# A change to a kernel

A Trainium2 kernel in raw Bass. Each change is traced through the code before it is run; then its result is given, and at the end why.

## The inputs

From the reference program:

~~~python
kernel_name = 'mk_gnn_preln_d4_gnn_r32_0d3510'
~~~

The reference program's inputs, by name, type and shape:

~~~text
x: float32 [3125, 128]
src: int32 [103125]
dst: int32 [103125]
edge_attr_16: float32 [103125, 16]
edge_weight: float32 [103125]
L0_gnn_W: float32 [128, 128]
L0_gnn_b: float32 [128]
L1_gnn_Wq: float32 [4, 128, 32]
L1_gnn_Wk: float32 [4, 128, 32]
L1_gnn_Wv: float32 [4, 128, 32]
L2_gnn_W_self: float32 [2, 128, 128]
L2_gnn_b_self: float32 [2, 128]
L2_gnn_W_neigh: float32 [2, 128, 128]
L2_gnn_b_neigh: float32 [2, 128]
L2_gnn_layer_bias: float32 [2, 128]
L2_gnn_W_agg: float32 [128, 128]
L2_gnn_b_agg: float32 [128]
L3_gnn_W: float32 [128, 128]
L3_gnn_edge_w: float32 [16, 128]
L3_gnn_b: float32 [128]
~~~

## The kernel

This version passes the check below. Parts that the changes do not touch are left out, as marked.

~~~python
from contextlib import ExitStack
from itertools import count
import concourse.bass as bass
from concourse import mybir
from concourse.alu_op_type import AluOpType as ALU
F32 = mybir.dt.float32
BF16 = mybir.dt.bfloat16
I32 = mybir.dt.int32
ACT = mybir.ActivationFunctionType
AX = mybir.AxisListType
N = 3125
E = 103125
D = 128
P = 125
TILES = N // P
WIN = 5
WINDOWS = N // WIN
WPT = P // WIN
# ... lines 19 to 33 left out
HEADS, HID = 4, 32
# ... lines 35 to 40 left out
COLS = 20
# ... lines 42 to 64 left out
def chained(eng, sem, start=0):
    done = [start]
    def link(ins):
        done[0] += 1
        ins.then_inc(sem, 1)
        eng.wait_ge(sem, done[0])
# ... lines 71 to 78 left out
def start_rows(eng, out, in_, done):
    eng.dma_start(out[0:EVEN], in_[0:EVEN]).then_inc(done, 16)
    eng.dma_start(out[EVEN:P], in_[EVEN:P]).then_inc(done, 16)
# ... lines 82 to 89 left out
def layer_norm(nc, dve, link, X, norm, var_ready, std_ready, inv_ready):
    stats, mv, rstd, lift = norm
    for s, (a, b) in enumerate(NORM_PARTS):
# ... lines 93 to 102 left out
def scale_rows(nc, act, X, H, norm, var_ready, std_ready, inv_ready, h_ready):
    stats, mv, rstd, lift = norm
    for s, (a, b) in enumerate(NORM_PARTS):
# ... lines 106 to 113 left out
def window_starts(nc, T, starts, X, ident, ones, iota, iota_tile, irregular, sort):
    JOINT, PIECES = 4, 9
    WIDE = TILES + 1
    PADDED = (CHUNKS + JOINT - 1) // JOINT * JOINT
    SIDE = JOINT * WIDE
    assert PADDED % (JOINT * PIECES) == 0 and WPT == TILES
    used = []
    with ExitStack() as c:
# ... lines 122 to 142 left out
        before = e(nc.sbuf_tensor(unique("before"), [TILES, TILES], F32))
        pairs = e(nc.sbuf_tensor(unique("pairs"), [SIDE, SIDE], F32))
# ... lines 145 to 147 left out
        first = e(nc.sbuf_tensor(unique("first"), [TILES, WPT], F32))
# ... lines 149 to 176 left out
        def vector(dve):
# ... lines 178 to 188 left out
            blocks = ident[0:SIDE, 0:SIDE].rearrange("p (j h) -> p j h", h=WIDE)
            link(nc.vector.tensor_reduce(fold[:], blocks.rearrange("p j h -> p h j"), axis=AX.X, op=ALU.add))
            link(nc.vector.tensor_reduce(same[:], blocks, axis=AX.X, op=ALU.add))
# ... lines 192 to 224 left out
            link(nc.vector.tensor_tensor(first[:], upto[:], hist[:], ALU.subtract))
            link(nc.vector.tensor_scalar(first[:], first[:], off_ps[:, 0:1], float(E - SEEN), ALU.add, ALU.min))
            link(nc.vector.tensor_copy(first_i[:], first[:]))
            marks["starts"] = count[0]
            link(nc.vector.tensor_scalar(end[:], upto[:], off_ps[:, 0:1], None, ALU.add))
            link(nc.vector.scalar_tensor_tensor(over[:], first[:], 1.0, end[:], ALU.mult, ALU.subtract))
# ... lines 231 to 237 left out
        def _(pe):
# ... lines 239 to 252 left out
            for k, n in enumerate((P, EGROUPS // EG, TILES)):
# ... lines 254 to 256 left out
        def _(sp):
# ... lines 258 to 260 left out
            with nc.allow_non_contiguous_dma(reason="an edge a row, and two of every edge group"):
# ... lines 262 to 265 left out
            with nc.allow_non_contiguous_dma(reason="runs of twenty edges, and one destination of every block"):
# ... lines 267 to 299 left out
def place_batches(nc, T, pool, sort, slots, first, end):
    fetch_batch(nc, T, sort, first)
    for b in range(first, end):
# ... lines 303 to 311 left out
def fetch_weights(sp, T, W, raw, parts, raw_in, rest_in):
    sources = (T["L0_gnn_W"], T["L2_gnn_W_self"][0], T["L2_gnn_W_self"][1], T["L2_gnn_W_neigh"][0],
               T["L2_gnn_W_neigh"][1], T["L2_gnn_W_agg"])
    for k, w in enumerate(sources):
        sp.dma_start(raw[:, k, :], w).then_inc(raw_in, 16)
    for k, name in enumerate(("Wq", "Wk", "Wv")):
# ... lines 318 to 321 left out
    for k, b in enumerate(rows):
        sp.dma_start(parts[0:1, 2 * k:2 * k + 2, :], b.rearrange("(o l) d -> o l d", o=1)).then_inc(rest_in, 16)
    for k, name in enumerate(("L0_gnn_b", "L2_gnn_b_agg", "L3_gnn_b")):
# ... lines 325 to 328 left out
        ins = nc.tensor.transpose(flipped[:, k // 4, (k % 4) * D:(k % 4 + 1) * D], raw[:, k, :], ident[:])
    ins.then_inc(turned, 1)
def keep_weights(nc, dve, W, parts, flipped, rest_in, turned, moved):
    dve.wait_ge(turned, 1)
    for k, name in enumerate(TURNED):
# ... lines 334 to 338 left out
def edge_slots(nc, T, W, starts, X, H, norm, ident, keys, w_parts, w_last16, w_last, steps, gathered, ones, irregular, sort, slots,
# ... lines 340 to 342 left out
    with ExitStack() as c:
# ... lines 344 to 346 left out
        rows = e(nc.sbuf_tensor(unique("rows"), [P, BLOCKS, KINDS - 1, SEEN], I32))
# ... lines 348 to 376 left out
        HALF = COLS // 2
# ... lines 378 to 384 left out
        nothing = e(nc.sbuf_tensor(unique("nothing"), [FULL, LISTS * SLOT], F32))
# ... lines 386 to 416 left out
        def _(pool):
# ... lines 418 to 433 left out
            for b in range(BLOCKS):
                for k, name in enumerate(("src", "dst", "edge_weight")):
# ... lines 436 to 441 left out
        def _(dve):
# ... lines 443 to 457 left out
            for b in range(SORT_BLOCKS):
                for k in range(2):
                    first, n = k * HALF, COLS - k * HALF
                    ins = nc.vector.tensor_tensor(alike[k][:, b].rearrange("p d (c e) -> p d c e", e=2),
                                                  list_of2[:, b, first:first + HALF].unsqueeze(2).broadcast_to([P, HALF, n // 2, 2]),
                                                  list_of[:, b, first:].rearrange("p (c e) -> p c e", e=2).unsqueeze(1)
# ... lines 464 to 553 left out
        def _(act):
            scale_rows(nc, act, X, H, norm, var_ready, std_ready, inv_ready, h_ready)
            for b in range(BLOCKS):
                for h in range(2):
                    act.wait_ge(turn_done, 2 * b + h + 1)
                    for k, out in enumerate((src_f, dst_in, weight)):
                        out = out[:].rearrange("p (w h) -> p h w", h=2)[:, h, b * P:(b + 1) * P]
                        nc.scalar.copy(out, turned[:, h, k * P:(k + 1) * P]).then_inc(copied, 1)
# ... lines 562 to 564 left out
            for k in range(2):
                if k:
                    act.wait_ge(rest_ready, 1)
                nc.scalar.copy(w_last16[:, :, k], tenth).then_inc(rounded, 1)
                nc.scalar.copy(w_parts[:, :, k], twice).then_inc(rounded, 1)
    return used
def adjacency(nc, T, counts, logs, weightsT, ident, keys, w_parts, w_last, steps, out_degree, in_parts, sort, slots, used_before):
    G = 2 * GRP
    ROUNDS = (TILES + 3) // 4
    after = [[0, 1], [2, 3], [4], [5], [6]]
# ... lines 575 to 579 left out
    with ExitStack() as c:
# ... lines 581 to 596 left out
        weighed = sem("pairs_weighed")
# ... lines 598 to 613 left out
        def known(t):
            return isinstance(t, int)
        def has(t):
            return not known(t) or t >= 0
# ... lines 618 to 642 left out
        def _(dve):
# ... lines 644 to 651 left out
            def tile(t, u):
                for q in range(NGRP):
                    b = (NGRP * u + q) % 2
                    if has(t - 1):
# ... lines 656 to 659 left out
                    if has(t - 1) or q >= 2:
# ... lines 661 to 663 left out
                    nc.vector.tensor_tensor(pair_weight[:, b, :, 0:WEIGHED].rearrange("p k g (a e) -> p k g a e", e=2),
                                            pair.unsqueeze(1).broadcast_to([P, 3, WEIGHED, FULL // 2, 2]),
                                            twice(w_parts, 3, WEIGHED, t, q).rearrange("p (k g) a e -> p k g a e", k=3),
                                            ALU.mult).then_inc(weighed, 1)
                    for back, p in DROPS[q]:
                        if has(t - back):
# ... lines 670 to 678 left out
        def _(pe):
# ... lines 680 to 695 left out
            def tile(t, u):
                for q in range(NGRP):
# ... lines 698 to 704 left out
                    pe.wait_ge(weighed, t * NGRP + (q + 1))
# ... lines 706 to 713 left out
                    if q == 0 and has(t - 2):
                        ins = sum_degrees(t - 2, u, b)
                    ins.then_inc(grouped, 1)
                    if has(t - 1):
# ... lines 718 to 725 left out
        def _(act):
# ... lines 727 to 729 left out
            def keep_degrees(t, b):
                nc.scalar.copy(row_of(degree_parts, t), built[b][0:P, SPARE:SPARE + TILES]).then_inc(summed, 1)
            def copy_round(t, u, r):
# ... lines 733 to 740 left out
                for p, (first, end) in enumerate(PIECES):
                    if r == first and has(t - 2):
                        act.wait_ge(log_stored[p][u], (t - u) * 16)
                nc.scalar.activation(log[:, u, here], flipped[0:P, b, 0:n], ACT.Ln, bias=tiny[:]).then_inc(straight, 1)
            def scale_last_pair(t, u, q):
                b = (NGRP * u + q) % 2
                act.wait_ge(made, t * NGRP + (q + 1))
                if has(t - 1) or q >= 2:
# ... lines 749 to 752 left out
            def tile(t, u):
                scale_last_pair(t, u, 0)
                act.wait_ge(free, t + 1)
                for q in range(NGRP):
# ... lines 757 to 762 left out
                    for c, out in enumerate((cT, wT)):
                        o = out[:, u, 0:N].rearrange("p (a w k) -> p w a k", w=WPT, k=WIN)[:, q * GRP:(q + 1) * GRP]
                        if c == 0 and q == 0 and has(t - 2):
                            keep_degrees(t - 2, b)
                        nc.scalar.copy(o, seen[:, :, c]).then_inc(copied, 1)
                    if has(t - 1):
# ... lines 769 to 777 left out
        def _(sp):
# ... lines 779 to 796 left out
            def tile(t, u):
                if has(t - 2):
                    turned_landed(t - 2, u)
                if has(t - 1):
                    landed(t - 1, 1 - u)
                for back, p in order:
                    if has(t - back):
# ... lines 804 to 806 left out
                if has(t - 1):
# ... lines 808 to 813 left out
            for p, (first, end) in enumerate(PIECES):
# ... lines 815 to 823 left out
def general_adjacency(nc, T, counts, logs, weightsT, iota, iota_tile, out_degree, in_parts):
# ... lines 825 to 827 left out
    with ExitStack() as c:
# ... lines 829 to 863 left out
        with nc.Fori(0, TILES) as t:
            with nc.Fori(0, TILES) as a:
                with nc.Block() as block:
# ... lines 867 to 899 left out
                    def _(pe):
                        def step(k, first=False, last=False):
                            pe.wait_ge(made, k * 2 + 4)
                            for j in range(STEP):
                                edge = dict(start=first and j == 0, stop=last and j == STEP - 1)
# ... lines 905 to 907 left out
                        step(0, first=True)
# ... lines 909 to 917 left out
                    def _(sp):
                        sp.wait_ge(copied, 1)
                        sp.wait_ge(logged, 2)
                        with nc.allow_non_contiguous_dma(reason="a block of a wider array"):
                            for k, out in enumerate((logs, weightsT, counts)):
# ... lines 923 to 947 left out
def move_tiles(nc, act, XT, flipped, turned, moved, before):
    for r, a0, n in quads():
        act.wait_ge(turned, before + r + 1)
        nc.scalar.copy(XT[:, a0 * P:(a0 + n) * P], flipped[:, r % 2, 0:n * P]).then_inc(moved, 1)
def gcn_layer(nc, T, counts, X, H, W, ones, out_degree, sort, slots, used_before):
    BUFS = 5
    own = []
    with ExitStack() as c:
# ... lines 956 to 987 left out
        def _(act):
# ... lines 989 to 991 left out
            for k in range(7):
                n = min(512, N - 512 * k)
                if k % 2:
                    nc.scalar.copy(aggT[:, 512 * k:512 * k + n], agg[:, k, 0:n]).then_inc(agg_moved, 1)
# ... lines 996 to 1021 left out
        def _(pe):
            pe.sem_inc(used, BUFS)
            nc.tensor.matmul(last[:, 0:D], ones[0:1, 0:P], W["bias"][0:1, 0, :], start=True, stop=True).then_inc(bias_done, 1)
            def turn(i, first=False, last_turn=False):
                for u in range(BUFS):
                    pe.wait_ge(scaled_done, i * BUFS + (u + 1))
                    pe.wait_ge(loaded[u], i * 32 + 32)
                    for k in range(7):
                        n = min(512, N - 512 * k)
                        ins = nc.tensor.matmul(agg[:, k, 0:n], scaled[:, u, :], block_in[:, u, 512 * k:512 * k + n],
                                               start=(first and u == 0), stop=(last_turn and u == BUFS - 1))
                    ins.then_inc(used, 1)
            turn(0, first=True)
# ... lines 1035 to 1046 left out
def regular_gcn_layer(nc, T, counts, X, H, W, ones, out_degree, sort, slots, used_before):
    BUFS = 5
    own = []
    with ExitStack() as c:
# ... lines 1051 to 1085 left out
        def _(act):
# ... lines 1087 to 1089 left out
            for k in range(7):
                n = min(512, N - 512 * k)
                if k % 2:
                    nc.scalar.copy(aggT[:, 512 * k:512 * k + n], agg[:, k, 0:n]).then_inc(agg_moved, 1)
# ... lines 1094 to 1127 left out
        def _(pe):
            pe.sem_inc(used, BUFS)
            nc.tensor.matmul(last[:, 0:D], ones[0:1, 0:P], W["bias"][0:1, 0, :], start=True, stop=True).then_inc(bias_done, 1)
            def turn(i, first=False, last_turn=False):
                for u in range(BUFS):
                    pe.wait_ge(scaled_done, i * (5 * BUFS) + 5 * (u + 1))
                    pe.wait_ge(loaded[u], i * 32 + 32)
                    for j in range(3):
                        for k in range(7):
                            n = min(512, N - 512 * k)
                            ins = nc.tensor.matmul(agg[:, k, 0:n], parts[:, u, j, :], block_in[:, u, 512 * k:512 * k + n],
                                                   start=(first and u == 0 and j == 0),
                                                   stop=(last_turn and u == BUFS - 1 and j == 2))
                    ins.then_inc(used, 1)
            turn(0, first=True)
# ... lines 1143 to 1202 left out
def project(nc, HT, W, QT, keysT, V):
# ... lines 1204 to 1207 left out
    with ExitStack() as c:
# ... lines 1209 to 1242 left out
        def _(act):
# ... lines 1244 to 1246 left out
            for r, a0, m in quads():
                if r % 2:
                    act.wait_ge(v_ready, r + 1)
                    act.wait_ge(v_moved, r)
                    nc.scalar.copy(V[:, a0:a0 + m, :].rearrange("p a d -> p (a d)"), out[0:P, 2 + r % 2, 0:m * D]).then_inc(v_moved, 1)
# ... lines 1252 to 1267 left out
def fetch_last_layer(nc, T, sp, last):
    with nc.allow_non_contiguous_dma(reason="runs of five edges, and one destination of every group"):
# ... lines 1270 to 1275 left out
    for half in range(2):
        for k in range(2):
            at = half * SECOND_ROWS + k * SLOT
            sp.dma_start(last["quad_mix"][at:at + EDIM, k, :], T["L3_gnn_edge_w"]).then_inc(last["in"], 16)
LAST_LOADS = 3 + EG + 4 + 1
def attention(nc, T, logs, keysT, X, H, QT, V, ident, last):
    PW = 4 * P
    PIECE = 2 * PW
    PAIR = 2 * HID
    GROUPS = len(quads())
    LAST = GROUPS - 1
    PIECES = [(p, PIECE * p, min(PIECE, N - PIECE * p)) for p in range((N + PIECE - 1) // PIECE)]
    TAIL = PIECES[-1][2]
# ... lines 1289 to 1297 stand in the diff
    with ExitStack() as c:
        e = c.enter_context
        sem = recorded_semaphores(nc, e, used)
        log_in = e(nc.sbuf_tensor(unique("log_in"), [P, N], F32))
        key = e(nc.sbuf_tensor(unique("key"), [D, 2, 2, P], F32))
        extra = e(nc.sbuf_tensor(unique("score"), [P, 2 * HEADS - 1, N], F32))
        rows = [H[:].rearrange("p t d -> p (t d)")[:, 0:N]] + [extra[:, k] for k in range(2 * HEADS - 1)]
        score = [rows[HEADS * u:HEADS * (u + 1)] for u in range(2)]
        one_by_one = {(0, 0)}
        def both_heads(u, first):
            k = HEADS * u + first - 1
            return extra[:, k:k + 2]
        rise = e(nc.sbuf_tensor(unique("rise"), [P, 2, 2 * PIECE], F32))
        weighed = e(nc.sbuf_tensor(unique("weighed"), [P, RING, HEADS, P], F32))
        peaks = e(nc.sbuf_tensor(unique("peaks"), [P, 2, HEADS, 2, len(PIECES)], F32))
        tiny = e(nc.sbuf_tensor(unique("tiny"), [P, 1], F32))
        shift = e(nc.sbuf_tensor(unique("shift"), [P, 2, HEADS], F32))
        total = e(nc.sbuf_tensor(unique("total"), [P, 2, HEADS], F32))
        share = e(nc.sbuf_tensor(unique("share"), [P, HEADS], F32))
        mixed_copy = e(nc.sbuf_tensor(unique("mixed_copy"), [D, P], F32))
        raw = e(nc.psum_tensor(unique("raw"), [P, HEADS, 512], F32))
# ... lines 1319 to 1325 stand in the diff
        tensor_go = sem("tensor_go")
        scored = sem("scored")
        risen = sem("risen")
        summed = sem("logs_added")
        added = sem("rise_added")
        shifted = sem("shifted")
        steepened = sem("peaks_steepened")
        tiny_made = sem("tiny_made")
        totalled = sem("totals_kept_positive")
        exped = sem("exped")
        turned = sem("probs_turned")
        moved_act = sem("moved_by_act")
        moved_dve = sem("moved_by_dve")
        valued = sem("values_summed")
        mix_copied = sem("mix_copied")
        mix_turned = sem("mix_turned")
        norm_steps = sem("norm_steps")
        finished = sem("finished")
        block = e(nc.Block())
        def known(t):
# ... lines 1346 to 1357 stand in the diff
            with eng.Fori(1, TILES // 2) as i:
                body(i * 2, 0)
                body(i * 2 + 1, 1)
            body(TILES - 1, 0)
            body(TILES, 1)
            body(TILES + 1, 0)
        def wait_moved(eng, t, a):
            if a in BY_ACT:
                eng.wait_ge(moved_act, t * len(BY_ACT) + by_act[a + 1])
            else:
                eng.wait_ge(moved_dve, t * (TILES - len(BY_ACT)) + by_dve[a + 1])
        def wait_slot(eng, t, a):
            if a >= RING:
                eng.wait_ge(valued, t * TILES + (a - RING + 1))
            elif not (known(t) and t == 0):
                before = TILES - 1 if a == 0 else TILES - 1 - RING + a
                eng.wait_ge(valued, t * TILES + (before + 1 - TILES))
        @block.sync
        def _(sp):
# ... lines 1377 to 1390 left out
            with nc.allow_non_contiguous_dma(reason="a part of a wider row"):
# ... lines 1392 to 1395 left out
                def tile(t, u):
                    next_logs(t)
                    sp.wait_ge(scored, t * GROUPS + GROUPS)
# ... lines 1399 to 1406 left out
        def _(pe):
            def score_group(t, u, g):
                if g == 0:
                    pe.wait_ge(key_loaded[u], (t - u) * 32 + 64)
                if not (known(t) and t == 0 and g == 0):
                    pe.wait_ge(risen, t * (2 * GROUPS) + 2 * g)
                    pe.wait_ge(summed, t * SUMS + 2 * g)
                pe.sem_inc(tensor_go, 1)
                if g < LAST:
                    for i in range(2):
                        for j in range(2):
                            part = slice(j * PAIR + i * HID, j * PAIR + (i + 1) * HID)
                            ins = nc.tensor.matmul(raw[:, 2 * i + j, 0:PW], key[part, u, g % 2, :], QT[part, PW * g:PW * (g + 1)],
                                                   start=True, stop=True)
                else:
                    for h in range(HEADS):
# ... lines 1423 to 1468 stand in the diff
        def _(act):
# ... lines 1470 to 1479 stand in the diff
                                         raw[:, 2 * half:2 * half + 2, 0:n], ACT.Relu, scale=1.0 / SLOPE - 1.0).then_inc(risen, 1)
            def exp_head(t, u, k):
                h = (2, 3, 0, 1)[k]
                act.wait_ge(added, t * (2 * GROUPS) + (2 * (GROUPS - 1) + k // 2 + 1))
                if k == 0:
                    act.wait_ge(shifted, t + 1)
                    if not (known(t) and t == 0):
                        act.wait_ge(finished, t * 1)
                nc.scalar.activation(score[u][h], score[u][h], ACT.Exp, bias=shift[:, u, h:h + 1],
                                     accum_out=total[:, u, h:h + 1]).then_inc(exped, 1)
            def steepen(t, u):
                act.wait_ge(summed, t * SUMS + SUMS)
                nc.scalar.activation(peaks[:, u, :, 1, :], peaks[:, u, :, 0, :], ACT.Copy, scale=1.0 / SLOPE).then_inc(steepened, 1)
            def keep_positive(t, u):
                act.wait_ge(exped, t * HEADS + HEADS)
                nc.scalar.activation(total[:, u, :], total[:, u, :], ACT.Relu, bias=tiny[:]).then_inc(totalled, 1)
            def move_probs(t, u, a):
                act.wait_ge(turned, t * TILES + (a + 1))
                wait_slot(act, t, a)
                nc.scalar.copy(weighed[:, a % RING].rearrange("p h d -> p (h d)"), probsT[:, a % 3, 0:PW]).then_inc(moved_act, 1)
            def copy_mixed(t):
                act.wait_ge(valued, t * TILES + TILES)
                act.wait_ge(mix_turned, t + 1)
                nc.scalar.copy(mixed_copy[:], mixedT).then_inc(mix_copied, 1)
            def tile(t, u):
                for g in range(GROUPS):
                    if has(t):
# ... lines 1507 to 1525 stand in the diff
        def _(dve):
            def add_logs(t, u, g):
                p, at, w = PIECES[g // 2]
                dve.wait_ge(scored, t * GROUPS + (g + 1))
                dve.wait_ge(log_loaded[p], t * 32 + 32)
                if not (known(t) and t < 2):
                    dve.wait_ge(turned, t * TILES + (min(8 * p + 8, TILES) - 2 * TILES))
                dve.sem_inc(vector_go, 1)
                order = (1, 0) if g < LAST else (2, 3, 0, 1)
                for k in order:
                    if k == 0:
                        dve.wait_ge(risen, t * (2 * GROUPS) + (2 * g + 1))
                        dve.sem_inc(vector_go, 1)
                    if g < LAST:
                        h = 2 * (g % 2) + k
                        halves = lambda x: x[:, at:at + w].rearrange("p (j n) -> p j n", j=2)
                        seen = raw[:, 2 * k:2 * k + 2, 0:PW]
                    else:
                        h = k
                        halves = lambda x: x[:, at:at + w]
                        seen = raw[:, h, 0:w]
                    nc.vector.tensor_tensor_reduce(out=halves(score[u][h]), in0=seen, in1=halves(log_in[:]), scale=1.0, scalar=FLOOR,
                                                   op0=ALU.add, op1=ALU.max, accum_out=peaks[:, u, h, 0, p:p + 1]).then_inc(summed, 1)
            def find_shift(t, u):
                dve.wait_ge(steepened, t + 1)
                if not (known(t) and t < 2):
                    dve.wait_ge(exped, t * HEADS - HEADS)
                nc.vector.tensor_reduce(shift[:, u, :], peaks[:, u].rearrange("p h s n -> p h (s n)"), axis=AX.X, op=ALU.max,
                                        negate=True).then_inc(shifted, 1)
            def move_probs(t, u, a):
                dve.wait_ge(turned, t * TILES + (a + 1))
                wait_slot(dve, t, a)
                nc.vector.tensor_copy(weighed[:, a % RING].rearrange("p h d -> p (h d)"), probsT[:, a % 3, 0:PW]).then_inc(moved_dve, 1)
            def finish(t, u):
                dve.wait_ge(totalled, t + 1)
                nc.vector.reciprocal(share[:], total[:, u, :]).then_inc(norm_steps, 1)
                dve.wait_ge(norm_steps, t + 1)
                dve.wait_ge(mix_turned, t + 2)
                own = row_of(X, t) if not known(t) else X[:, t, :]
                for h in range(HEADS):
                    head = slice(h * HID, (h + 1) * HID)
                    ins = nc.vector.scalar_tensor_tensor(own[:, head], mixed[:, head], share[:, h:h + 1], own[:, head], ALU.mult, ALU.add)
# ... lines 1568 to 1582 stand in the diff
            dve.sem_inc(finished, 1)
            all_tiles(dve, tile)
        @block.gpsimd
        def _(pool):
            def tile(t, u):
                for g in range(GROUPS):
# ... lines 1589 to 1596 stand in the diff
                            h = 2 * (g % 2) + 1 - k
                            nc.gpsimd.tensor_tensor(score[u][h][:, here], score[u][h][:, here],
                                                    rise[:, b, PIECE * (1 - k):PIECE * (2 - k)], ALU.add).then_inc(added, 1)
                            continue
                        pool.wait_ge(summed, t * SUMS + (2 * g + 2 * k + 2))
                        risen_pair = rise[:, b, TAIL * first:TAIL * (first + 2)].rearrange("p (k n) -> p k n", k=2)
                        if (u, first) in one_by_one:
                            nc.gpsimd.tensor_tensor(score[u][first][:, here], score[u][first][:, here], risen_pair[:, 0], ALU.add)
                            nc.gpsimd.tensor_tensor(score[u][first + 1][:, here], score[u][first + 1][:, here], risen_pair[:, 1],
                                                    ALU.add).then_inc(added, 1)
                        else:
                            pair = both_heads(u, first)[:, :, here]
                            nc.gpsimd.tensor_tensor(pair, pair, risen_pair, ALU.add).then_inc(added, 1)
# ... lines 1610 to 1630 left out
def fetch_weight_slice(sp, weightsT, ring, loaded, chunk, first, n):
# ... lines 1632 to 1634 left out
    start_rows(sp, ring[:, slot, 0:n, :], weightsT[first:first + n, :, cols].rearrange("t p c -> p t c"), loaded[slot])
def weighted_layers(nc, T, weightsT, ring, loaded, X, H, HT, Z, W, ones, per_node, ident, sort, slots):
# ... lines 1637 to 1639 left out
    half = len(order[0])
# ... lines 1641 to 1643 left out
    for G, (step, t0, n) in enumerate(groups):
        mine = [(step, t, min(2, t0 + n - t)) for t in range(t0, t0 + n, 2)]
        pairs_of.append(range(len(pairs), len(pairs) + len(mine)))
        pairs += mine
    pairs_in_step = len(pairs) // 2
    place = [{t: k for k, (s, t, m) in enumerate(pairs) if s == step} for step in range(2)]
    with ExitStack() as c:
# ... lines 1651 to 1654 left out
        mixed = e(nc.sbuf_tensor(unique("mixed"), [P, 2, D], F32))
# ... lines 1656 to 1671 left out
        added = e(nc.semaphore(unique("rows_added")))
# ... lines 1673 to 1677 left out
        def _(sp):
            with nc.allow_non_contiguous_dma(reason="some columns of some tiles"):
                for G, (step, t0, n) in enumerate(groups):
                    if G < 2 or step == 1 and G - half < kept:
# ... lines 1682 to 1687 left out
        def _(act):
            for k, (step, t, m) in enumerate(pairs):
                act.wait_ge(turned, k + 1)
                nc.scalar.copy(HT[:, t * P:(t + m) * P], flipped[:, k % 2, 0:m * P]).then_inc(moved, 1)
        @block.vector
        def _(dve):
            link = chained(dve, row_steps)
            def total_group(G):
                step, t0, n = groups[G]
                dve.wait_ge(chunk_used, per * (G + 1))
                if step:
                    dve.wait_ge(moved, max(place[0][t] for t in range(t0, t0 + n, 2)) + 1)
                nc.vector.tensor_tensor(total[:, G % 2, 0:n * P], agg[:, G % 2, 0:n * P], HT[:, t0 * P:(t0 + n) * P],
                                        ALU.add).then_inc(totalled, 1)
            def make_rows(k):
# ... lines 1703 to 1707 left out
                for i in range(m):
                    ins = nc.vector.scalar_tensor_tensor(mixed[:, i, :], lin[:, k % 2, i, 0:D], per_node[:, t + i:t + i + 1],
                                                         self_part[:, i, :], ALU.mult, ALU.add)
                link(ins)
                nc.vector.scalar_tensor_tensor(into[:, t:t + m, :], mixed[:, 0:m, :], SLOPE, mixed[:, 0:m, :], ALU.mult,
                                               ALU.max).then_inc(rows_done, 1)
            def add_output(k):
                step, t, m = pairs[k]
                dve.wait_ge(multiplied, k - pairs_in_step + 1)
                nc.vector.tensor_tensor(X[:, t:t + m, :], X[:, t:t + m, :], out[:, 0:m, :], ALU.add).then_inc(added, 1)
# ... lines 1718 to 1730 left out
        def _(pe):
            for i, at in enumerate((3, 4, 1)):
                ins = nc.tensor.matmul(bias_ps[:, i, :], ones[0:1, 0:P], W["bias"][0:1, at, :], start=True, stop=True)
            ins.then_inc(bias_done, 1)
            def sum_slice(G, j):
# ... lines 1736 to 1741 left out
                if not (step and G - half < kept):
                    before = sum(1 for x in range(slot, chunk + 1, SLOTS2) if not half * per <= x < (half + kept) * per)
                    pe.wait_ge(loaded[slot], 32 * before)
                if step and G == half:
                    last = max(k for k, (s, t, m) in enumerate(pairs[:pairs_in_step])
# ... lines 1747 to 1777 left out
            def multiply_output(G):
                for k in pairs_of[G]:
                    step, t, m = pairs[k]
                    pe.wait_ge(moved, k + 1)
                    if k > pairs_in_step:
                        pe.wait_ge(added, k - pairs_in_step)
# ... lines 1784 to 1787 left out
            for G in range(len(groups) + 1):
                for j in range(per):
                    if G < len(groups):
                        sum_slice(G, j)
                    if G:
                        if j == 0:
                            apply_weights(G - 1)
                        elif j == 2:
                            turn_rows(G - 1)
                        elif j == 3 and groups[G - 1][0]:
                            multiply_output(G - 1)
def general_edges(nc, T, src_i, dst_i, dst_rel, attr, attrT, mix, index, gathered, message, acc, bias, ident,
                  iota, iota_tile, projected):
    with ExitStack() as c:
# ... lines 1802 to 1816 left out
        with nc.Fori(0, TILES) as t:
            with nc.Block() as block:
# ... lines 1819 to 1834 left out
                def _(pe):
                    pe.sem_inc(reduced, 1)
                    def group(g, first=False, last=False):
# ... lines 1838 to 1846 left out
                        for k in range(EG):
                            ins = nc.tensor.matmul(sums[:], message[:, 0, k, :], hot[:, k, :], start=first and k == 0,
                                                   stop=last and k == EG - 1)
                        ins.then_inc(reduced, 1)
                    group(0, first=True)
# ... lines 1852 to 1877 left out
def edge_layer(nc, T, X, HT, W, ones, ident, iota, iota_tile, irregular, projected, block_base, slots, last):
# ... lines 1879 to 1892 left out
    with ExitStack() as c:
        e = c.enter_context
        rows = e(nc.sbuf_tensor(unique("xw_rows"), [P, TILES, D], F32))
# ... lines 1896 to 1914 left out
        def load_block(sp, b):
            u = b % BLOCK_BUFFERS
            by_half = slots[b].rearrange("r (j l x) w -> r j l (x w)", l=2, x=2)
            for half in range(2):
                at = half * SECOND_ROWS
                sp.dma_start(pay[:, u, :, at:at + 2 * SLOT], by_half[:, :, half, :]).then_inc(slots_in[u], 16)
# ... lines 1921 to 1927 left out
        with ExitStack() as c1:
# ... lines 1929 to 1950 left out
            def _(pool):
# ... lines 1952 to 1958 left out
                for half in range(2):
                    nc.gpsimd.affine_select(out=ramp[:, 2 * half:2 * half + 2], in_=ramp[:, 2 * half:2 * half + 2],
                                            compare_op=ALU.not_equal, fill=1.0, base=-EDIM - half * SECOND_ROWS,
# ... lines 1962 to 2001 left out
            def _(act):
                for r, a0, n in quads():
                    act.wait_ge(multiplied, r + 1)
                    nc.scalar.copy(rows[:, a0:a0 + n, :].rearrange("p a d -> p (a d)"), lin[:, r % 2, 0:n * D]).then_inc(copied, 1)
                def round_list(r):
                    _, s0, n = fours[r]
                    act.wait_ge(listed, r + 1)
                    nc.scalar.copy(table[:, s0:s0 + n, 0, :], strided[:, r % 2, 0:n * D].rearrange("p (s d) -> p s d", d=D)
                                   ).then_inc(rounded, 1)
                def round_rest(r):
                    _, s0, n = fours[r]
                    act.wait_ge(left, 2 * r if r else 1)
                    nc.scalar.copy(table[:, s0:s0 + n, 1, :], rest[:, r % 3, 0:n, :]).then_inc(rounded, 1)
# ... lines 2015 to 2046 left out
        with ExitStack() as c2:
# ... lines 2048 to 2061 left out
            HALF = EG * D // 2
# ... lines 2063 to 2072 left out
            added = e(nc.semaphore(unique("sums_added")))
# ... lines 2074 to 2088 left out
            def _(sp):
# ... lines 2090 to 2104 left out
                with nc.allow_non_contiguous_dma(reason="runs of five edges"):
# ... lines 2106 to 2116 left out
            def _(act):
                def keep_slots(r):
# ... lines 2119 to 2121 left out
                    nc.scalar.copy(pay_t16[:, r % 2, :], tr_ps[:, 0:FULL]).then_inc(s_kept, 1)
                    nc.scalar.copy(pay_t[:, r % 2, :], tr_ps[:, 0:FULL]).then_inc(s_kept, 1)
                def copy_mixed(r):
                    act.wait_ge(s_mixed, r + 1)
                    need(act, s_sent, r - 1)
                    nc.scalar.copy(edge_mix[:, r % 2, :].rearrange("p (l n) -> p l n", l=2), mixed_ps[:, :, 0:2 * D]
                                   ).then_inc(s_copied, 1)
                def keep_attributes(g):
                    act.wait_ge(turned, g + 1)
                    need(act, factored, g - 1)
                    nc.scalar.copy(attrT[:, g % 2, :], flat).then_inc(kept, 1)
# ... lines 2133 to 2143 left out
            def _(pe):
# ... lines 2145 to 2158 left out
                def mix_attributes(r):
                    need(pe, s_copied, r)
                    for half in range(2):
                        rows = slice(half * SECOND_ROWS, half * SECOND_ROWS + 2 * SLOT)
                        ins = nc.tensor.matmul(mixed_ps[:, half, 0:2 * D], pay_t[rows, r % 2, :],
# ... lines 2164 to 2190 left out
                def factors(g):
                    pe.wait_ge(kept, g + 1)
                    need(pe, made, g)
                    need(pe, added, g)
# ... lines 2195 to 2227 left out
            def _(dve):
# ... lines 2229 to 2260 left out
                def add_item(g):
                    base = dve.value_load(base_i[0:1, FIRST + g:FIRST + g + 1], min_val=0, max_val=N - 1)
                    dve.wait_ge(reduced, g + 1)
                    need(dve, added, g)
                    need(dve, s_added, blocks_added[0])
                    nc.vector.tensor_tensor(acc[:, bass.ds(base, SPAN)], acc[:, bass.ds(base, SPAN)], sums, ALU.add).then_inc(added, 1)
                    items_added[0] += 1
                def add_block(b):
# ... lines 2269 to 2271 left out
                    need(dve, added, items_added[0])
# ... lines 2273 to 2295 left out
        with ExitStack() as c3:
# ... lines 2297 to 2299 left out
            added = e(nc.semaphore(unique("acc_added")))
# ... lines 2301 to 2303 left out
            def _(pe):
                for r, a0, n in quads():
                    if r >= 2:
                        pe.wait_ge(added, r - 1)
# ... lines 2308 to 2311 left out
            def _(dve):
                for r, a0, n in quads():
                    dve.wait_ge(turned, r + 1)
                    part = X[:, a0:a0 + n, :].rearrange("p a d -> p (a d)")
                    nc.vector.tensor_tensor(part, part, back[:, r % 2, 0:n * D], ALU.add).then_inc(added, 1)
            @block.sync
            def _(sp):
                out = T["out"].rearrange("(t p) f -> p t f", p=P)
                for r, a0, n in quads():
                    sp.wait_ge(added, r + 1)
                    start_rows(sp, out[:, a0:a0 + n, :], X[:, a0:a0 + n, :], stored)
                sp.wait_ge(stored, 32 * len(quads()))
def program(nc, T):
# ... lines 2325 to 2337 left out
    with ExitStack() as whole:
# ... lines 2339 to 2398 left out
        with sb("HT", [D, LISTS * DEPTH]) as HT:
            with ExitStack() as steps:
# ... lines 2401 to 2404 left out
                def first_weights(sp):
                    with nc.allow_non_contiguous_dma(reason="some columns of some tiles"):
# ... lines 2407 to 2431 left out
~~~

## The check

Each version is built for the chip and then run in the instruction-level simulator with its race detector on. The run must end, and the outputs must be finite and agree with the reference within bounds. A version can fail by a data race, a semaphore race, a deadlock, NaN or inf, wrong values, a read of memory that it has not written, or a refusal by the build. The simulator fills memory that was never written with NaN and refuses most reads of bytes that still belong to an earlier tile.

## Change 1, to the kernel above

~~~diff
--- before.py
+++ after.py
@@ -1289,9 +1289,15 @@
     SUMS = 2 * LAST + HEADS
     assert LAST == 2 * (len(PIECES) - 1) and TAIL == P
     RING = 6
-    VALUES = ((12, 13, 14, 15), (16, 17, 18), (19, 20, 21), (22, 23, 24), (0, 1, 2, 3), (4, 5, 6, 7), (8, 9, 10, 11))
-    LATE = 4
-    BY_ACT = (0, 2, 3, 4, 6, 7, 8, 10, 11)
+    TURNS_OLD = ((8, 9, 10, 11), (12, 13, 14, 15), (16, 17, 18, 19), (20, 21, 22, 23), (24,), (), ())
+    TURNS_NEW = ((), (), (), (), (0, 1, 2), (3, 4, 5), (6, 7))
+    SUMS_OLD = ((3, 4, 5, 6, 7), (8, 9, 10, 11, 12), (13, 14, 15), (16, 17, 18, 19, 20), (21, 22, 23, 24), (), ())
+    SUMS_NEW = ((), (), (), (), (), (0, 1, 2), ())
+    MIX_STEP = LAST
+    MIX_AFTER = 6
+    COPY_STEP = 4
+    SWAPPED = LAST - 1
+    BY_ACT = (0, 4, 5, 7)
     by_act = [sum(1 for x in BY_ACT if x < a) for a in range(TILES + 1)]
     by_dve = [a - by_act[a] for a in range(TILES + 1)]
     used = []
@@ -1319,7 +1325,9 @@
         probsT = e(nc.psum_tensor(unique("probsT"), [P, 3, 512], F32))
         values_ps = e(nc.psum_tensor(unique("mixed_values"), [D, 512], F32))
         mixedT = values_ps[:, 0:P]
-        mixed = probsT[:, 0, 0:D]
+        bank_turn = lambda a: a if a <= MIX_AFTER else a + 1
+        before_in_bank = {bank_turn(a): a for a in range(TILES)}
+        mixed = probsT[:, (MIX_AFTER + 1) % 3, 0:D]
         key_loaded = [sem(f"key_loaded{u}") for u in range(2)]
         log_loaded = [sem(f"log_loaded{p}") for p in range(len(PIECES))]
         vector_go = sem("vector_go")
@@ -1346,12 +1354,8 @@
             return isinstance(t, int)
         def has(t):
             return not known(t) or 0 <= t < TILES
-        def values_of(t, g):
-            if g < LATE:
-                return (t - 2, VALUES[g]) if has(t - 2) else (t, ())
-            return (t - 1, VALUES[g]) if has(t - 1) else (t, ())
-        def values_before(t, g):
-            return values_of(t, g - 1) if g else values_of(t - 1, GROUPS - 1)
+        def blocks(old, new, t, u, g):
+            return ([(t - 2, u, a) for a in old[g] if has(t - 2)] + [(t - 1, 1 - u, a) for a in new[g] if has(t - 1)])
         def all_tiles(eng, body):
             body(0, 0)
             body(1, 1)
@@ -1423,46 +1427,51 @@
                         head = slice(h * HID, (h + 1) * HID)
                         ins = nc.tensor.matmul(raw[:, h, 0:TAIL], key[head, u, h // 2, :], QT[head, PW * g:N], start=True, stop=True)
                 ins.then_inc(scored, 1)
+            def wait_bank(t, place):
+                if place == MIX_AFTER + 4:
+                    pe.wait_ge(finished, t + 1)
+                elif place >= 3:
+                    wait_moved(pe, t, before_in_bank[place - 3])
+                elif not (known(t) and t == 0):
+                    wait_moved(pe, t - 1, (23, 24, 22)[place])
             def turn_probs(t, u, a):
                 if a == 0:
                     pe.wait_ge(exped, t * HEADS + HEADS)
-                if a >= 3:
-                    wait_moved(pe, t, a - 3)
-                elif not (known(t) and t == 0):
-                    wait_moved(pe, t - 1, (24, 22, 23)[a])
-                if a == 6 and not (known(t) and t == 0):
-                    pe.wait_ge(finished, t + 1)
-                b = a % 3
+                place = bank_turn(a)
+                if not (place == MIX_AFTER + 4 and known(t) and t == 0):
+                    wait_bank(t, place)
                 for h in range(HEADS):
-                    ins = nc.tensor.transpose(probsT[:, b, h * P:(h + 1) * P], score[u][h][:, a * P:(a + 1) * P],
+                    ins = nc.tensor.transpose(probsT[:, place % 3, h * P:(h + 1) * P], score[u][h][:, a * P:(a + 1) * P],
                                               ident[0:P, 0:P])
                 ins.then_inc(turned, 1)
             def sum_values(t, a):
                 wait_moved(pe, t, a)
+                if a == 0 and not (known(t) and t == 0):
+                    pe.wait_ge(mix_copied, t * 1)
                 for h in range(HEADS):
                     ins = nc.tensor.matmul(mixedT[h * HID:(h + 1) * HID], V[:, a, h * HID:(h + 1) * HID],
                                            weighed[:, a % RING, h, :], start=(a == 0), stop=(a == TILES - 1))
                 ins.then_inc(valued, 1)
             def turn_mixed(t):
                 if has(t + 1):
-                    wait_moved(pe, t + 1, 3)
+                    wait_bank(t + 1, MIX_AFTER + 1)
                 pe.wait_ge(mix_copied, t + 1)
                 nc.tensor.transpose(mixed, mixed_copy[:], ident[:]).then_inc(mix_turned, 1)
             def tile(t, u):
                 for g in range(GROUPS):
-                    if g == LATE + 1 and has(t - 2):
-                        turn_mixed(t - 2)
                     if has(t):
                         score_group(t, u, g)
-                    of, now = values_of(t, g)
-                    of_u = u if g < LATE else 1 - u
-                    was, done = values_before(t, g)
-                    for a in now[:2]:
-                        turn_probs(of, of_u, a)
-                    for a in done:
-                        sum_values(was, a)
-                    for a in now[2:]:
-                        turn_probs(of, of_u, a)
+                    turns = blocks(TURNS_OLD, TURNS_NEW, t, u, g)
+                    for of, of_u, a in turns:
+                        if a <= MIX_AFTER or g != MIX_STEP:
+                            turn_probs(of, of_u, a)
+                    if g == MIX_STEP and has(t - 2):
+                        turn_mixed(t - 2)
+                    for of, of_u, a in turns:
+                        if a > MIX_AFTER and g == MIX_STEP:
+                            turn_probs(of, of_u, a)
+                    for of, _, a in blocks(SUMS_OLD, SUMS_NEW, t, u, g):
+                        sum_values(of, a)
             pe.sem_inc(mix_turned, 1)
             all_tiles(pe, tile)
         @block.scalar
@@ -1470,10 +1479,13 @@
             def raise_group(t, u, g):
                 b = (GROUPS * u + g) % 2
                 act.wait_ge(scored, t * GROUPS + (g + 1))
-                if not (known(t) and t == 0 and g < 2):
-                    act.wait_ge(added, t * (2 * GROUPS) + 2 * (g - 1))
                 n = PW if g < LAST else TAIL
                 for half in range(2):
+                    if not (known(t) and t == 0 and g < 2):
+                        if g == 0:
+                            act.wait_ge(added, t * (2 * GROUPS) + (half - 3))
+                        elif half == 0:
+                            act.wait_ge(added, t * (2 * GROUPS) + 2 * (g - 1))
                     if half == 1:
                         act.wait_ge(summed, t * SUMS + 2 * g + (1 if g < LAST else 2))
                     nc.scalar.activation(rise[:, b, 2 * n * half:2 * n * (half + 1)].rearrange("p (k n) -> p k n", k=2),
@@ -1507,19 +1519,15 @@
                         raise_group(t, u, g)
                         if g == LAST:
                             steepen(t, u)
-                    of, now = values_of(t, g)
-                    of_u = u if g < LATE else 1 - u
-                    mine = [a for a in now if a in BY_ACT]
-                    for a in mine[:1]:
-                        move_probs(of, of_u, a)
-                    if g == LATE and has(t - 2):
+                    for of, of_u, a in blocks(TURNS_OLD, TURNS_NEW, t, u, g):
+                        if a in BY_ACT:
+                            move_probs(of, of_u, a)
+                    if g == COPY_STEP and has(t - 2):
                         copy_mixed(t - 2)
                     if g < HEADS and has(t - 1):
                         exp_head(t - 1, 1 - u, g)
                     if g == HEADS and has(t - 1):
                         keep_positive(t - 1, 1 - u)
-                    for a in mine[1:]:
-                        move_probs(of, of_u, a)
             act.wait_ge(tiny_made, 1)
             all_tiles(act, tile)
         @block.vector
@@ -1568,15 +1576,13 @@
                 ins.then_inc(finished, 1)
             def tile(t, u):
                 for g in range(GROUPS):
-                    if g == LATE + 1 and has(t - 2):
-                        finish(t - 2, u)
                     if has(t):
                         add_logs(t, u, g)
-                    of, now = values_of(t, g)
-                    of_u = u if g < LATE else 1 - u
-                    for a in now:
+                    for of, of_u, a in blocks(TURNS_OLD, TURNS_NEW, t, u, g):
                         if a not in BY_ACT:
                             move_probs(of, of_u, a)
+                    if g == MIX_STEP and has(t - 2):
+                        finish(t - 2, u)
                     if g == LAST and has(t):
                         find_shift(t, u)
             nc.vector.memset(tiny[:], TINY).then_inc(tiny_made, 1)
@@ -1589,8 +1595,8 @@
                     b = (GROUPS * u + g) % 2
                     p, at, w = PIECES[g // 2]
                     here = slice(at, at + w)
-                    for k, first in enumerate((2, 0)):
-                        if k == 0:
+                    for at_once, (k, first) in enumerate(((0, 2), (1, 0)) if g != SWAPPED else ((1, 0), (0, 2))):
+                        if at_once == 0:
                             pool.wait_ge(risen, t * (2 * GROUPS) + (2 * g + 2))
                         if g < LAST:
                             pool.wait_ge(summed, t * SUMS + (2 * g + k + 1))
~~~

### Trace

1. The diff, hunk by hunk.
- Constants: `VALUES`/`LATE` become `TURNS_OLD/NEW`, `SUMS_OLD/NEW`, `MIX_STEP=LAST`, `MIX_AFTER=6`, `COPY_STEP=4`, `SWAPPED`; `BY_ACT=(0,4,5,7)` alters the `moved_act`/`moved_dve` counts.
- PSUM: `mixed` moves from `probsT` bank 0 to bank 7%3=1; `bank_turn` skips place 7.
- `blocks` replaces `values_of`.
- PE: `wait_bank`, a `mix_copied` wait before sum 0, new order of turns, mix and sums.
- ACT: `raise_group` waits for `added` per half when g is 0; moves all precede `copy_mixed`.
- DVE: `finish` moves from g=5 to after the moves of g=6.
- Pool: the two additions of g=5 swap.

2. Sizes. TILES=25, PW=500, PIECE=1000, GROUPS=7, LAST=6, SUMS=16, four pieces, TAIL=125. At tile t, turns of t-2 are 8-11, 12-15, 16-19, 20-23, 24 at g=0..4, and turns of t-1 are 0-2, 3-5, 6-7 at g=4..6. Each block is turned once, in ascending order. Sums of t-1 are 0-2 at g=5; sums of t-2 are 3-7, 8-12, 13-15, 16-20, 21-24 at g=0..4. All 25 appear, so `valued` and `turned` still rise by 25 a tile.

3. Are the move counters right? ACT moves 0 (g=4), 4 and 5 (g=5), 7 (g=6): 4 per tile, matching `t * len(BY_ACT) + by_act[a + 1]`. DVE moves 24 of t-2, then 1, 2, 3, 6 of t-1, then 8.. next tile: 21 per tile in ascending order. The counters agree.

4. Banks of `probsT`. Places are a for a≤6 and a+1 above. Places 23, 24, 25 hold a=22, 23, 24 in banks 2, 0, 1. `(23, 24, 22)[place]` gives bank 0 block 23, bank 1 block 24, bank 2 block 22: right. Turn 8 (place 9) waits for block 6, turn 10 (place 11) for 7, turn 11 (place 12) for 8, turn 12 (place 13) for 9. The missing key 7 would be looked up only for place 10, which takes the `finished` branch.

5. Mixed in bank 1. `turn_mixed(t-2)` comes after turn 6 of t-1 and waits `before_in_bank[4]`, block 4, bank 1's last user. Turn 9 of t-1 waits `finished >= t`; with the initial increment, `finish(s)` leaves s+2, so it needs `finish(t-2)`. That is the right reader, so PE and DVE cannot meet in bank 1.

6. Does tile 0 lose a wait? No mix occurs at tile 1 (`has(-1)` is false), and turn 9 of tile 0 is traced at tile 2 with a register, waiting `finished >= 1`, already met. Bank 1 was last filled by block 4. Turn 7 (place 8) waits for block 5, `moved_act >= 3`, which counts the moves of 0, 4 and 5. ACT is strict FIFO, per the Trainium skill's PSUM page, and the third increment follows the second move, so block 4 has been read. Closed by that wait.

7. The end. At tile 26, `turn_mixed(24)` has no `wait_bank`, as `has(25)` is false. Bank 1 then holds block 24 (place 25), and `sum_values(24, 24)` at g=4 already waited for its move. At tile 25 the ordinary wait applies to tile 24.

8. `weighed` ring, six slots, tested as a deadlock question.
- g=0: turn 11 waits move 8, which wants value 2 from the earlier g=5. Sums 3-7 want moves up to 7, of which 7 wants value 1. Moves 9-11 want values 3-5, issued in this step.
- g=1: turn 15 waits move 12 (value 6, from g=0); sum 12 waits the same.
- g=2: turn 19 waits move 16 (value 10, from g=1); sum 15 wants move 15 (value 9).
- g=3: turn 23 waits move 20 (value 14, from g=2); sum 20 the same.
- g=4: turn 24 waits move 21 (value 15); turns 0, 1, 2 wait moves 23, 24, 22 (values 17, 18, 16). Sums follow.
- g=5: turn 3 waits move 0, wanting value 24 of the older tile, issued in g=4. Turns 4 and 5 want moves 1 and 2 (values 19, 20).
- g=6: turn 6 wants move 3 (value 21), turn 7 move 5 (value 23).
No wait reaches forward on PE. The slot predecessors (24 for a=0, 18+a for 1..5) match a%6.

9. `score` reuse. `add_logs(t)` waits turned of t-2 up to 8p+8: 8 at g=0, 16 at g=2, 24 at g=4, 25 at g=6. PE finishes these at the previous g=6, and at g=1, g=3, g=4. Each is earlier than the score group that needs the sums, so no cycle with `summed`. Turn 0 of t-1 waits all four exps, issued on ACT at g=0..3, before its g=4 moves.

10. `values_ps`. Sum 0 of t-1 with `start=True` waits `mix_copied >= t-1`, i.e. `copy_mixed(t-2)` at ACT g=4. That copy waits 25 values and `mix_turned >= t-1`, reached by `turn_mixed(t-3)` at the previous g=6. PE's g=4 sums precede both. For tile 0 the bank has no earlier attention copy, and skipping is sound. The later `turn_mixed(t-2)` waits the same copy, so `mixed_copy` is written before it is read.

11. `finish` at g=6. `mix_turned >= t` comes from PE g=6, which needs move 3 (DVE g=5), move 4 (ACT g=5) and the copy (ACT g=4). `totalled` came a tile earlier. `find_shift` after it needs `steepened`, which ACT issues before move 7. Could `exp_head(t-1, k=0)` overwrite `total` of t-3 too soon? It waits `finished >= t-1`, i.e. `finish(t-3)`, at tile t-1's g=6. It closes. `share` after `reciprocal` is still guarded by `norm_steps`.

12. `rise` per half. Buffer (7u+g)%2: tile t's g=0 reuses the previous tile's g=5. Half 0 writes columns 0:1000 after added 14t-3, the 11th addition of t-1. The swap makes that k=1, reading `PIECE * (1-k)` = 0. Half 1 waits 14t-2, the k=0 read of 1000:2000. Correct. g=1 waits 14t (previous g=6); g=6 waits 14t+10 (g=4 done). Tile 0, g<2 has fresh buffers.

13. Pool at g=5. k=1 waits `summed` 2g+2, k=0 waits 2g+1, already met. DVE sums the odd head first, then the even head; Pool's heads are even for k=1 and odd for k=0, so each addend is present. `at_once == 0` waits both rises before either add. At g=6 the order stays (0,2), (1,0), matching `exp_head`'s heads 2, 3 then 0, 1.

14. Operands. `mixed` is [125,128] F32 within one bank, no GpSimd PSUM operand is added, and no tensor is added. The sync body's hidden lines do not show whether a removed name is used there; nothing printed suggests it.

15. Forecast: a pass. The riskiest access is turn 9 of tile 0 into bank 1 with `finished` already met; turn 7's wait for block 5, `moved_act >= 3`, closes it. The early overwrite of half of `rise` is closed by the swapped additions at g=5.

Verdict before the run: it passes the check (chance of passing: 92 in 100).

### Result

The version failed with a data race.

~~~text
PsumBankConflict: PSUM bank conflict (core 0): PE WRITE(probsT_292) and the earlier Activation READ(probsT_292) both use PSUM bank 5, partitions 0-31, and nothing orders them: the earlier instruction is Activation instruction #1141 and engine PE is only synchronized with Activation instructions through #1139.
Prior Instruction I-8677 : ACT TensorCopy wait:S[values_summed_314]>=2 out=[dt.float32@weighed_284_set+500:[[3000, 125], [1, 500]]] in=[dt.float32@probsT_292_set+512:[[1536, 125], [1, 500]]]  update:S[moved_by_act_312]++1
Current Instruction I-7057 :  PE Matmult wait:S[finished_318]>=R[PE_tmp_7054] out=[dt.float32@probsT_292_set+512:[[1536, 125], [1, 125]]] in=[dt.float32@ident_7_set:[[128, 125], [1, 125]], dt.float32@H_2_set+1125:[[3200, 125], [1, 125]]] start_tensor_calc=True stop_tensor_calc=True is_transpose=True tile_size=(128, 128) tile_position=(0, 0) 
~~~

## Trying a fix

PE's write is block 9's transpose: `H_2_set+1125` is 9*125, and place 10 gives bank 1, `probsT` offset 512. ACT's read is block 7's move: `weighed` offset 500 is slot 1, 7%6, and its wait for value 2 belongs to 7 of tile 0. Yet block 7 was transposed at place 8, bank 2. The change made PE write `place % 3`, while both `move_probs` kept `probsT[:, a % 3, 0:PW]`, right only up to block 6. From 7 on each move reads another bank than its block's. PE's waits follow places, so block 9 waits only for `finished`, which says nothing of move 7. The values would be wrong too, so an added wait would not do. Both copies, ACT's and DVE's, have to read `bank_turn(a) % 3`; returning PE to `a % 3` would undo the change's free place for `mixed`.

~~~diff
--- before.py
+++ after.py
@@ -1509,5 +1509,5 @@
                 act.wait_ge(turned, t * TILES + (a + 1))
                 wait_slot(act, t, a)
-                nc.scalar.copy(weighed[:, a % RING].rearrange("p h d -> p (h d)"), probsT[:, a % 3, 0:PW]).then_inc(moved_act, 1)
+                nc.scalar.copy(weighed[:, a % RING].rearrange("p h d -> p (h d)"), probsT[:, bank_turn(a) % 3, 0:PW]).then_inc(moved_act, 1)
             def copy_mixed(t):
                 act.wait_ge(valued, t * TILES + TILES)
@@ -1564,5 +1564,5 @@
                 dve.wait_ge(turned, t * TILES + (a + 1))
                 wait_slot(dve, t, a)
-                nc.vector.tensor_copy(weighed[:, a % RING].rearrange("p h d -> p (h d)"), probsT[:, a % 3, 0:PW]).then_inc(moved_dve, 1)
+                nc.vector.tensor_copy(weighed[:, a % RING].rearrange("p h d -> p (h d)"), probsT[:, bank_turn(a) % 3, 0:PW]).then_inc(moved_dve, 1)
             def finish(t, u):
                 dve.wait_ge(totalled, t + 1)
~~~

Every move now reads the bank its block was written to, and PE's waits through `before_in_bank` name that bank's last reader. Block 7 is read from bank 2, and block 10 at place 11 waits for it; block 4, bank 1's reader before block 9, is covered by turn 7's wait for block 5. No count, wait or allocation changes. What remains is a fault that the early stop hid, in the new mix order, the halves of `rise` or unprinted lines. Chance of passing: 90 in 100.

The patched version passed the check.

The pass bears out that the moves must read the bank where PE put the block. It cures the fault, adds no wait and gives up nothing of the change: `mixed` keeps its free place, and the new order of turns, sums and mix stays. The two hunks ran together, so neither is proven alone; the patched version was not run on a chip. No further printed read of `probsT` needs mending.

## Why change 1 failed

The rule that decides the case is in the message and in the Trainium skill's PSUM page: a TensorE write and a ScalarE read must not meet in one bank and quadrant.

Before the change PE wrote with `b = a % 3` and waited for `a - 3`, so writer, reader and wait shared one map.

A chip would be harmed. Even without overlap, in tile 0 block 7's copy takes block 4's data if it runs before turn 9, and block 9's if it runs after; an overlap raises `PSUM_COLLISION`. Neither was run on a chip.

The trace in hindsight. Step 4 worked out banks from `bank_turn` for the transposes and assumed that the moves read the same ones, though the change touches neither `move_probs` body.

Step 5 then concluded that PE and DVE cannot meet in bank 1. That is false: DVE's move 10 reads 10 % 3 = 1, while turn 12, at place 13, writes bank 1 after waiting only for move 9. Step 6 proved that block 4 had been moved before turn 9, which is true, but never asked which bank move 7 reads. Step 7 relied on the move of block 24 having emptied bank 1, while that move reads 24 % 3 = 0. Step 15 named the right write, turn 9 of tile 0, and closed it against the wrong reader. In the patched version these arguments hold, because the moves read by place.

The counts of `moved_act` and `moved_dve`, the ring arithmetic of step 8 and the `rise` halves of step 12 stand on recount.

To carry over. When a change remaps which PSUM bank a producer writes, compute the bank in every consumer's own expression, unchanged ones included, at the first index where the old and new maps differ.
